# A change to a kernel

A Trainium2 kernel in raw Bass. Each change is traced through the code before it is run; then its result is given, and at the end why.

## The inputs

The reference program's inputs, by name, type and shape:

~~~text
L0_attn_x: float32 [8, 1024, 256]
L0_attn_W_attn: float32 [768, 256]
L0_attn_b_attn: float32 [768]
L0_attn_W_proj: float32 [256, 256]
L0_attn_b_proj: float32 [256]
L0_attn_rel_emb: float32 [32, 16]
L0_ffn_in_proj_w: float32 [768, 256]
L0_ffn_in_proj_b: float32 [768]
L0_ffn_out_proj_w: float32 [256, 256]
L0_ffn_out_proj_b: float32 [256]
L0_ffn_ln1_g: float32 [256]
L0_ffn_ln1_b: float32 [256]
L0_ffn_ln2_g: float32 [256]
L0_ffn_ln2_b: float32 [256]
L0_ffn_wg: float32 [256, 8]
L0_ffn_w1: float32 [8, 256, 1024]
L0_ffn_b1: float32 [8, 1024]
L0_ffn_w2: float32 [8, 1024, 256]
L0_ffn_b2: float32 [8, 256]
~~~

## The kernel

This version passes the check below. Parts that the changes do not touch are left out, as marked.

~~~python
from contextlib import ExitStack
import numpy as np
import concourse.bass as bass
from concourse import mybir
F32 = mybir.dt.float32
BF16 = mybir.dt.bfloat16
I32 = mybir.dt.int32
U32 = mybir.dt.uint32
ALU = mybir.AluOpType
ACT = mybir.ActivationFunctionType
AX = mybir.AxisListType
P = 128
B, T, C = 8, 1024, 256
S = B * T
KB = C // P
TILES = S // P
GT = 4
GW = GT * P
NG = TILES // GT
EPS = 1e-5
FH = 4
FD = C // FH
NE = 8
FF = 1024
CAP = S // NE
AH = 16
AD = C // AH
HG = 4
NHG = AH // HG
QB = T // P
NBUCKET, MAXDIST = 32, 128
BIG = 2.0 ** 100
PITCH = 4 * P
def bucket_starts():
    half = NBUCKET // 2
    d = np.arange(2 * P)
    far = half + (np.log(np.maximum(d, half).astype(np.float32) / np.float32(half) + np.float32(1e-10))
                  / np.float32(np.log(MAXDIST / half)) * np.float32(NBUCKET - half)).astype(np.int32)
    bucket = np.where(d < half, d, np.minimum(far, NBUCKET - 1))
    return [int(np.argmax(bucket == b)) if (bucket == b).any() else None for b in range(NBUCKET)]
class Core:
    def __init__(self, nc, ctx):
        self.nc, self.ctx = nc, ctx
        self.ps = ctx.enter_context(nc.psum_tensor("banks", [P, 8, 512], F32))
        self.tables = ctx.enter_context(nc.semaphore("tables"))
        self.indirect = [ctx.enter_context(nc.semaphore(f"indirect{i}")) for i in range(16)]
        self.past = None
    def keep(self, name, shape, dt=F32):
        return self.ctx.enter_context(self.nc.sbuf_tensor(name, shape, dt))
class Phase(ExitStack):
    def __init__(self, core, name, of=None):
        super().__init__()
        self.core, self.name = core, name
        self.sems, self.held = (of.sems, of.held) if of else ([], ExitStack())
    def sb(self, name, shape, dt=F32):
        return self.enter_context(self.core.nc.sbuf_tensor(f"{self.name}_{name}", shape, dt))
    def sem(self, name):
        sem = self.held.enter_context(self.core.nc.semaphore(f"{self.name}_{name}"))
        self.sems.append(sem)
        return sem
    def block(self):
        self.callback(self._pass)
        return self.enter_context(self.core.nc.Block())
    def clear_past(self):
        if self.core.past:
            for sem in self.core.past.sems:
                self.core.nc.gpsimd.sem_clear(sem)
    def _pass(self):
        if self.core.past:
            self.core.past.held.close()
        self.core.past = self
def wait_apart(eng, sem, value):
    eng.wait_ge(sem, value)
    if not isinstance(value, int):
        eng.nop(nofuse=True)
def row_bcast(ap_1d, n):
    return bass.AP(tensor=ap_1d.tensor, offset=ap_1d.offset, ap=[[0, P], [1, n]])
def each(count, body):
    for g in range(count):
        body(g, g % 2)
def under(g, k):
    return isinstance(g, int) and g < k
def over(ap, count, at):
    return ap.unsqueeze(at).to_broadcast(list(ap.shape[:at]) + [count] + list(ap.shape[at:]))
def prepare(core, d, relrow):
    nc = core.nc
    FB = FF // P
    core.ident = core.keep("ident", [P, P])
    core.identb = core.keep("identb", [P, P], BF16)
    core.mask = core.keep("mask", [P, 4 * P], BF16)
    core.before = core.keep("before", [P, P])
    core.ones = core.keep("ones", [P, P])
    core.winT = core.keep("winT", [P, KB, 3 * C + NE])
    core.woutT = core.keep("woutT", [P, KB, C + NE])
    core.wattnT = core.keep("wattnT", [P, KB, 3 * C])
    core.wprojT = core.keep("wprojT", [P, KB, C])
    core.wg = core.keep("wg", [P, KB, NE])
    core.rows = {k: core.keep("row_" + k, [P, C + NE if k == "ffn_v" else C]) for k in
                 ("ffn_v", "ffn_out", "ln1_g", "ln1_b", "ln2_g", "ln2_b", "attn_v", "proj")}
# ... lines 100 to 105 stand in the diff
    starts = bucket_starts()
    order = [(b, s) for b, s in enumerate(starts) if s is not None]
    with Phase(core, "const") as ph:
        wraw = ph.sb("wraw", [P, 16, C])
        b1raw = ph.sb("b1raw", [NE * FB, P])
        s_b1, s_b1ps, s_b1sb = (ph.sem(x) for x in ("b1", "b1ps", "b1sb"))
        embT = ph.sb("embT", [AH, NBUCKET])
        rel = ph.sb("rel", [AH, NBUCKET])
        line = ph.sb("line", [AH, 2, 3 * P])
        zero = ph.sb("zero", [AH, P])
        col = ph.sb("col", [P, P], I32)
        coli = ph.sb("coli", [P, P], I32)
        colf = ph.sb("colf", [P, P])
        s_w = [ph.sem(f"w{k}") for k in range(4)]
        s_emb, s_rows, s_line = (ph.sem(x) for x in ("emb", "rows", "line"))
        s_pool, s_dve, s_ident, s_tps, s_tsb, s_linesb = (
            ph.sem(x) for x in ("pool", "dve", "ident", "tps", "tsb", "linesb"))
        jobs = []
        for m in range(6):
            jobs.append((m, core.winT, m * P))
        for m in range(2):
            jobs.append((6 + m, core.woutT, m * P))
        for m in range(6):
            jobs.append((8 + m, core.wattnT, m * P))
        for m in range(2):
            jobs.append((14 + m, core.wprojT, m * P))
        block = ph.block()
        @block.sync
        def _(sp):
            with nc.allow_non_contiguous_dma("small transposed loads"):
                sp.dma_start(embT[:, :], d["L0_attn_rel_emb"].rearrange("b h -> h b")).then_inc(s_emb, 16)
                sp.dma_start(core.ffn_qk_b[:, :], d["L0_ffn_in_proj_b"][0:2 * C].rearrange("(j p) -> p j", p=P)).then_inc(s_rows, 16)
                sp.dma_start(core.attn_qk_b[:, :], d["L0_attn_b_attn"][0:2 * C].rearrange("(j p) -> p j", p=P)).then_inc(s_rows, 16)
            for k, (name, at, n) in enumerate((("L0_ffn_in_proj_w", 0, 6), ("L0_ffn_out_proj_w", 6, 2),
                                               ("L0_attn_W_attn", 8, 6), ("L0_attn_W_proj", 14, 2))):
                sp.dma_start(wraw[:, at:at + n, :], d[name].rearrange("(m p) c -> p m c", p=P)).then_inc(s_w[k], 16)
            sp.dma_start(b1raw[:, :], d["L0_ffn_b1"].rearrange("e (k p) -> (e k) p", p=P)).then_inc(s_b1, 16)
            sp.wait_ge(s_linesb, 2)
            sp.dma_start(relrow, line[:, :, :]).then_inc(s_line, 16)
            sp.wait_ge(s_line, 16)
            sp.wait_ge(s_rows, 16 * 11)
        @block.gpsimd
        def _(pool):
            nc.gpsimd.memset(core.ident[:, :], 0.0).then_inc(s_pool, 1)
            nc.gpsimd.memset(core.ones[:, :], 1.0).then_inc(s_pool, 1)
            pool.wait_ge(s_pool, 2)
            nc.gpsimd.affine_select(out=core.ident[:, :], in_=core.ident[:, :], compare_op=ALU.not_equal, fill=1.0,
                                    base=0, pattern=[[-1, P]], channel_multiplier=1).then_inc(s_ident, 1)
            nc.gpsimd.affine_select(out=core.before[:, :], in_=core.ones[:, :], compare_op=ALU.is_gt, fill=0.0,
# ... lines 155 to 160 stand in the diff
            def link(ins):
                n[0] += 1
                ins.then_inc(s_dve, 1)
                dve.wait_ge(s_dve, n[0])
            link(nc.vector.memset(zero[:, :], 0.0))
            dve.wait_ge(s_emb, 16)
            link(nc.vector.tensor_scalar(rel[:, :], embT[:, :], -1.0, embT[:, NBUCKET - 1:NBUCKET], ALU.mult, ALU.add))
            for j, (b, lo) in enumerate(order):
                hi = order[j + 1][1] if j + 1 < len(order) else 2 * P
                w, at = hi - lo, 2 * P - hi
                while w:
                    step = min(w, P)
                    nc.vector.tensor_scalar(line[:, 0, at:at + step], zero[:, 0:step], rel[:, b:b + 1], None, ALU.add)
                    at, w = at + step, w - step
                w, at = hi - lo + (hi == 2 * P), P - 1 + lo
                while w:
                    step = min(w, P)
                    nc.vector.tensor_scalar(line[:, 1, at:at + step], zero[:, 0:step], rel[:, b:b + 1], None, ALU.add)
                    at, w = at + step, w - step
            nc.vector.memset(line[:, 1, 0:P - 1], BIG).then_inc(s_linesb, 1)
            nc.vector.memset(line[:, 0, 2 * P:3 * P], BIG).then_inc(s_linesb, 1)
            dve.wait_ge(s_ident, 2)
            link(nc.vector.tensor_copy(core.identb[:, :], core.ident[:, :]))
            link(nc.vector.tensor_scalar(coli[:, :], col[:, :], 15, None, ALU.bitwise_and))
            link(nc.vector.tensor_copy(colf[:, :], coli[:, :]))
            for h in range(FH):
                link(nc.vector.tensor_scalar(core.mask[:, h * P:(h + 1) * P], colf[:, :], 1.0, -BIG, ALU.min, ALU.mult))
            link(nc.vector.tensor_scalar(core.own[:, :], colf[:, 0:16], 1.0, -1.0, ALU.min, ALU.mult))
            link(nc.vector.tensor_scalar(core.own[:, :], core.own[:, :], 1.0, None, ALU.add))
            dve.wait_ge(s_rows, 16 * 11)
            link(nc.vector.tensor_scalar(core.rows["ln2_g"][:, :], core.rows["ln2_g"][:, :], 0.5, None, ALU.mult))
            link(nc.vector.tensor_scalar(core.rows["ln2_b"][:, :], core.rows["ln2_b"][:, :], 0.5, None, ALU.mult))
            dve.wait_ge(s_b1ps, 1)
            nc.vector.tensor_copy(core.b1T[:, :], core.ps[:, 7, 0:NE * FB]).then_inc(s_b1sb, 1)
        @block.scalar
        def _(act):
            act.dma_start(core.wg[:, :, :], d["L0_ffn_wg"].rearrange("(k p) e -> p k e", p=P)).then_inc(s_rows, 16)
            for dst, src, n in (("ffn_v", d["L0_ffn_in_proj_b"][2 * C:3 * C], C), ("ffn_out", d["L0_ffn_out_proj_b"], C),
                                ("ln1_g", d["L0_ffn_ln1_g"], C), ("ln1_b", d["L0_ffn_ln1_b"], C),
                                ("ln2_g", d["L0_ffn_ln2_g"], C), ("ln2_b", d["L0_ffn_ln2_b"], C),
                                ("attn_v", d["L0_attn_b_attn"][2 * C:3 * C], C), ("proj", d["L0_attn_b_proj"], C)):
                act.dma_start(core.rows[dst][:, 0:n], row_bcast(src, n)).then_inc(s_rows, 16)
            for i, (_, dst, at) in enumerate(jobs):
                act.wait_ge(s_tps, i + 1)
                nc.scalar.copy(dst[:, :, at:at + P],
                               core.ps[:, i % 4, 0:KB * P].rearrange("p (k c) -> p k c", k=KB)).then_inc(s_tsb, 1)
        @block.tensor
        def _(pe):
            pe.wait_ge(s_ident, 1)
            for i, (slot, _, _) in enumerate(jobs):
                if slot in (0, 6, 8, 14):
                    pe.wait_ge(s_w[(0, 6, 8, 14).index(slot)], 16)
                if i >= 4:
                    pe.wait_ge(s_tsb, i - 3)
                for k in range(KB):
                    mm = nc.tensor.transpose(core.ps[:, i % 4, k * P:(k + 1) * P], wraw[:, slot, k * P:(k + 1) * P],
                                             core.ident[:, :])
                mm.then_inc(s_tps, 1)
            pe.wait_ge(s_b1, 16)
            nc.tensor.transpose(core.ps[:, 7, 0:NE * FB], b1raw[:, :], core.ident[0:NE * FB, 0:NE * FB]).then_inc(s_b1ps, 1)
def ffn_attention(core, ph, lend, x, rows, logits, first, tables, early_loads):
    nc = core.nc
    xg = x.rearrange("(p t) c -> p (t c)", p=P)
    rowsg = rows.rearrange("(p t) c -> p t c", p=P)
    wide, kv, xs, ys, back = lend
    CN = C + NE
    LW = P // 16
    xin, xb, xres = (wide.take(2, GT, C) for _ in range(3))
    vv = wide.take(2, GT, CN)
# ... lines 230 to 236 stand in the diff
    gh = wide.take(KB, 2 * NE)
    gc = wide.take(KB, NE)
    cmp = wide.take(2, 2 * FH * LW)
    mx, rsum, rinv = (wide.take(2 * FH) for _ in range(3))
    xst, xmv, xve, xrs, xnm, xnb = (wide.take(GT, 6), wide.take(GT, 2), wide.take(GT), wide.take(GT), wide.take(GT),
                                    wide.take(GT))
    yst, ymv, yve, yrs, ynm, ynb = (wide.take(GT, 6), wide.take(GT, 2), wide.take(GT), wide.take(GT), wide.take(GT),
                                    wide.take(GT))
    qT, kT = kv.take(2, FH // 2, GW), kv.take(2, FH // 2, GW)
    xT = xs.take(2, KB, GW)
    y1 = back.take(2, GT, C)
    s_load = [ph.sem("load0"), ph.sem("load1")]
    s_store = [ph.sem("store0"), ph.sem("store1")]
    s_ahead = [ph.sem("ahead0"), ph.sem("ahead1")]
    s_xb = ph.sem("xb")
    (s_xst, s_xmv, s_xve, s_xrs, s_xnb, s_xn, s_xres, s_xTps, s_xTsb, s_qkps, s_qsb, s_ksb, s_vps, s_vsb) = (
        ph.sem(x) for x in ("xst", "xmv", "xve", "xrs", "xnb", "xn", "xres", "xTps", "xTsb", "qkps", "qsb", "ksb",
                            "vps", "vsb"))
    (s_seed, s_sps, s_cmp, s_mx, s_dif, s_exp, s_rsum, s_rinv, s_pn, s_px, s_pTps, s_pTsb, s_ops, s_osb) = (
        ph.sem(x) for x in ("seed", "sps", "cmp", "mx", "dif", "exp", "rsum", "rinv", "pn", "px", "pTps", "pTsb",
                            "ops", "osb"))
    (s_yps, s_res, s_yst, s_ymv, s_yve, s_yrs, s_ynb, s_yn, s_ymul, s_y1, s_lgsb) = (
        ph.sem(x) for x in ("yps", "res", "yst", "ymv", "yve", "yrs", "ynb", "yn", "ymul", "y1", "lgsb"))
    s_back, s_wback, s_cols, s_gh, s_sums, s_centred, s_gc, s_gps, s_gate = (ph.sem(x) for x in (
        "back", "wback", "cols", "gh", "sums", "centred", "gc", "gps", "gate"))
    bank = [core.ps[:, i, :] for i in range(8)]
    TR, QK, VA, SA, PT, OO = 0, 1, 2, 4, 6, 7
    QK_ORDER = (2, 3, 0, 1)
    pairv = core.ps[:, VA:VA + 2, :]
    pairs = core.ps[:, SA:SA + 2, :]
    def exist(n):
        return not under(n, 1), not isinstance(n, int) or n < NG - 1, not isinstance(n, int) or n < NG - 2
    def sync(sp):
        def store(n, u):
            sp.wait_ge(s_y1, n + 1)
            sp.dma_start(rowsg[:, bass.ds(n * GT, GT), 0:C], y1[:, u, :, :]).then_inc(s_store[u], 16)
        def ahead(n, u):
            sp.wait_ge(s_xb, n + 1)
            sp.dma_start(rowsg[:, bass.ds(n * GT, GT), C:2 * C], xb[:, u, :, :]).then_inc(s_ahead[u], 16)
        def body(n, u):
            if not under(n, 2):
                sp.wait_ge(s_xres, n - 1)
                sp.wait_ge(s_xTps, 2 * n - 2)
            sp.dma_start(xin[:, u, :, :].rearrange("p t c -> p (t c)"),
                         xg[:, bass.ds(n * GT * C, GT * C)]).then_inc(s_load[u], 16)
            if not under(n, 1):
                ahead(n - 1, 1 - u)
            if not under(n, 4):
                store(n - 4, u)
            if n == NG - 1:
                early_loads(sp)
            if first and 2 <= n < 2 + len(tables):
                sp.dma_start(*tables[n - 2]).then_inc(core.tables, 16)
        each(NG, body)
        ahead(NG - 1, (NG - 1) % 2)
        for n in range(NG - 4, NG):
            store(n, n % 2)
        for u in range(2):
            sp.wait_ge(s_store[u], 16 * (NG // 2))
            sp.wait_ge(s_ahead[u], 16 * (NG // 2))
    def tensor(pe):
        def gate_weights():
            for i, row in enumerate(("ln1_g", "ln1_b", "ffn_out")):
                for k in range(KB):
                    nc.tensor.matmul(bank[OO][:, 2 * i + k:2 * i + k + 1], core.rows[row][:, k * P:(k + 1) * P],
                                     core.ident[:, 0:1], start=True, stop=True)
            for k in range(KB):
                for j in range(KB):
                    mm = nc.tensor.transpose(bank[PT][:, (2 * k + j) * P:(2 * k + j + 1) * P],
                                             core.woutT[:, j, k * P:(k + 1) * P], core.ident[:, :])
            mm.then_inc(s_back, 1)
            pe.wait_ge(s_gh, 4)
            for k in range(KB):
                mm = nc.tensor.matmul(bank[VA][:, 0:2 * NE], core.ones[:, :], gh[:, k, :], start=(k == 0),
                                      stop=(k == KB - 1))
            mm.then_inc(s_sums, 1)
            pe.wait_ge(s_wback, 1)
            pe.wait_ge(s_centred, 1)
            for j in range(KB):
                for k in range(KB):
# ... lines 317 to 347 left out
        def project_v(n, u, h):
# ... lines 349 to 353 left out
            for t in (2 * h, 2 * h + 1):
                for k in range(KB):
                    mm = nc.tensor.matmul(bank[VA + t % 2][:, 0:CN], xT[:, u, k, t * P:(t + 1) * P],
# ... lines 357 to 391 left out
        def project_out(n, h, last):
# ... lines 393 to 399 left out
            for t in (2 * h, 2 * h + 1):
                for k in range(KB):
                    mm = nc.tensor.matmul(bank[VA + t % 2][:, 0:CN], oT[:, k, t * P:(t + 1) * P],
# ... lines 403 to 420 left out
        def body(n, u):
            prev, nxt, nxt2 = exist(n)
# ... lines 423 to 451 left out
    def scalar(act):
# ... lines 453 to 459 left out
        def y_norm(n, u):
            act.wait_ge(s_ynb, n + 1)
            if not under(n, 2):
                act.wait_ge(s_store[u], (n - u) * 8)
            for t in range(GT):
                ins = nc.scalar.activation(y1[:, u, t, :], res[:, t, :], ACT.Identity, bias=ynb[:, t:t + 1],
                                           scale=yrs[:, t:t + 1])
            ins.then_inc(s_yn, 1)
        def seed(q):
            act.wait_ge(s_cmp, q)
            nc.scalar.copy(pairs, over(core.mask[:, :], 2, 1)).then_inc(s_seed, 1)
        def exps(q):
            act.wait_ge(s_dif, q + 1)
            nc.scalar.activation(cmp[:, q % 2, :], cmp[:, q % 2, :], ACT.Exp).then_inc(s_exp, 1)
        def xT_out(n, u, k):
            act.wait_ge(s_xTps, 2 * n + k + 1)
            if not under(n, 2):
                act.wait_ge(s_qkps, 4 * n - 4)
                act.wait_ge(s_vps, 2 * n - 2)
            nc.scalar.copy(xT[:, u, k, :], bank[TR]).then_inc(s_xTsb, 1)
        def k_out(n, u, i):
            j = QK_ORDER[i]
            act.wait_ge(s_qkps, 4 * n + i + 1)
            if not under(n, 2):
                act.wait_ge(s_sps, 2 * n - 2)
            nc.scalar.activation(kT[:, u, j - 2, :], bank[QK], ACT.Identity, bias=core.ffn_qk_b[:, j:j + 1],
                                 scale=1.0).then_inc(s_ksb, 1)
        def o_out(n, t):
            act.wait_ge(s_ops, 4 * n + t + 1)
            if not under(n, 1):
                act.wait_ge(s_yps, 2 * n - 1 + t // 2)
            nc.scalar.copy(oT[:, :, t * P:(t + 1) * P], bank[OO][:, 0:KB * P].rearrange(
                "p (k c) -> p k c", k=KB)).then_inc(s_osb, 1)
        if first:
            act.wait_ge(s_back, 1)
            nc.scalar.copy(wback[:, :, :].rearrange("p k c -> p (k c)"), bank[PT]).then_inc(s_wback, 1)
        x_norm(0, 0)
        xT_out(0, 0, 0)
        xT_out(0, 0, 1)
        k_out(0, 0, 0)
        k_out(0, 0, 1)
        x_norm(1, 1)
        xT_out(1, 1, 0)
        seed(1)
        exps(0)
        xT_out(1, 1, 1)
        seed(2)
        exps(1)
        def body(n, u):
            prev, nxt, nxt2 = exist(n)
            if nxt:
                k_out(n + 1, 1 - u, 0)
                k_out(n + 1, 1 - u, 1)
            if prev:
                y_norm(n - 1, 1 - u)
            o_out(n, 0)
            o_out(n, 1)
            if nxt2:
                x_norm(n + 2, u)
            o_out(n, 2)
            if nxt:
                seed(2 * n + 3)
                exps(2 * n + 2)
            o_out(n, 3)
            if nxt2:
                xT_out(n + 2, u, 0)
                xT_out(n + 2, u, 1)
                seed(2 * n + 4)
            if nxt:
                exps(2 * n + 3)
        each(NG, body)
        y_norm(NG - 1, (NG - 1) % 2)
    def vector(dve):
        def x_stats(n, u):
            dve.wait_ge(s_load[u], (n - u) * 8 + 16)
            for t in range(GT):
                ins = nc.vector.bn_stats(xst[:, t, :], xin[:, u, t, :])
            ins.then_inc(s_xst, 1)
            wait_apart(dve, s_xst, n + 1)
            if not under(n, 1):
                dve.wait_ge(s_xnb, n)
            for t in range(GT):
# ... lines 542 to 549 stand in the diff
                ins = nc.vector.bn_stats(yst[:, t, :], res[:, t, :])
            ins.then_inc(s_yst, 1)
            wait_apart(dve, s_yst, n + 1)
            if not under(n, 1):
                dve.wait_ge(s_ynb, n)
            for t in range(GT):
# ... lines 556 to 563 stand in the diff
                dve.wait_ge(s_px, 2 * q - 2)
            nc.vector.tensor_reduce(cmp[:, q % 2, :].rearrange("p (b x) -> p b x", b=2),
                                    pairs.rearrange("p b (x i) -> p b x i", i=16), AX.X, ALU.max).then_inc(s_cmp, 1)
            dve.wait_ge(s_cmp, q + 1)
            pair = cmp[:, q % 2, :].rearrange("p (h l) -> p h l", l=LW)
            nc.vector.tensor_reduce(mx[:, :], pair, AX.X, ALU.max).then_inc(s_mx, 1)
            dve.wait_ge(s_mx, q + 1)
            nc.vector.tensor_tensor(pair, pair, over(mx[:, :], LW, 2), ALU.subtract).then_inc(s_dif, 1)
        def normalise(q):
            pair = cmp[:, q % 2, :].rearrange("p (h l) -> p h l", l=LW)
            dve.wait_ge(s_exp, q + 1)
            nc.vector.tensor_reduce(rsum[:, :], pair, AX.X, ALU.add).then_inc(s_rsum, 1)
            dve.wait_ge(s_rsum, q + 1)
            nc.vector.reciprocal(rinv[:, :], rsum[:, :]).then_inc(s_rinv, 1)
            dve.wait_ge(s_rinv, q + 1)
            nc.vector.tensor_tensor(pair, pair, over(rinv[:, :], LW, 2), ALU.mult).then_inc(s_pn, 1)
        def pT_out(n, t):
            dve.wait_ge(s_pTps, 4 * n + t + 1)
            if not (under(n, 1) and t < 1):
                dve.wait_ge(s_ops, 4 * n + t)
            nc.vector.tensor_copy(probT[:, :], bank[PT]).then_inc(s_pTsb, 1)
        def q_out(n, u, j):
            dve.wait_ge(s_qkps, 4 * n + QK_ORDER.index(j) + 1)
            if not under(n, 2):
                dve.wait_ge(s_sps, 2 * n - 2)
            nc.vector.tensor_scalar(qT[:, u, j, :], bank[QK], core.ffn_qk_b[:, j:j + 1], FD ** -0.5,
                                    ALU.add, ALU.mult).then_inc(s_qsb, 1)
        def v_out(n, u, h):
            dve.wait_ge(s_vps, 2 * n + h + 1)
            if not under(n, 2):
                dve.wait_ge(s_ops, 4 * n - 4)
            nc.vector.tensor_tensor(vv[:, u, 2 * h:2 * h + 2, :], pairv[:, :, 0:CN],
                                    over(core.rows["ffn_v"][:, :], 2, 1), ALU.add).then_inc(s_vsb, 1)
        def y_out(n, u, h):
            dve.wait_ge(s_yps, 2 * n + h + 1)
            dve.wait_ge(s_xres, n + 1)
            if not under(n, 1):
# ... lines 601 to 615 stand in the diff
            dve.wait_ge(s_back, 1)
            nc.vector.tensor_copy(cols[:, :], bank[OO][:, 0:6]).then_inc(s_cols, 1)
            dve.wait_ge(s_cols, 1)
            for i in range(2):
                for k in range(KB):
                    nc.vector.tensor_scalar(gh[:, k, i * NE:(i + 1) * NE], core.wg[:, k, :], cols[:, 2 * i + k:2 * i + k + 1],
                                            None, ALU.mult).then_inc(s_gh, 1)
            dve.wait_ge(s_gh, 4)
            dve.wait_ge(s_sums, 1)
            nc.vector.tensor_copy(core.gate_row[:, :], bank[VA][:, NE:2 * NE])
            for k in range(KB):
                ins = nc.vector.scalar_tensor_tensor(out=core.winT[:, k, 3 * C:3 * C + NE], in0=bank[VA][:, 0:NE],
                                                     scalar=-1.0 / C, in1=gh[:, k, 0:NE], op0=ALU.mult, op1=ALU.add)
            ins.then_inc(s_centred, 1)
            dve.wait_ge(s_centred, 1)
            for k in range(KB):
                ins = nc.vector.tensor_scalar(gc[:, k, :], core.winT[:, k, 3 * C:3 * C + NE], cols[:, 4 + k:5 + k],
                                              None, ALU.mult)
            ins.then_inc(s_gc, 1)
            dve.wait_ge(s_gps, 1)
            nc.vector.tensor_copy(core.woutT[:, :, C:CN], bank[QK][:, 0:KB * NE].rearrange("p (k e) -> p k e", k=KB))
            nc.vector.tensor_copy(core.rows["ffn_v"][:, C:CN], bank[VA + 1][:, 0:NE]).then_inc(s_gate, 1)
        x_stats(0, 0)
        if first:
            gate_weights()
            dve.wait_ge(s_gate, 1)
        x_stats(1, 1)
        v_out(0, 0, 0)
        q_out(0, 0, 0)
        q_out(0, 0, 1)
        own_scores(0)
        normalise(0)
        own_scores(1)
        def body(n, u):
            prev, nxt, nxt2 = exist(n)
            if prev:
                y_out(n - 1, 1 - u, 1)
            normalise(2 * n + 1)
            if prev:
                y_stats(n - 1)
# ... lines 656 to 670 stand in the diff
                own_scores(2 * n + 2)
                v_out(n + 1, 1 - u, 0)
                normalise(2 * n + 2)
                own_scores(2 * n + 3)
# ... lines 675 to 681 stand in the diff
            if not under(n, 1):
                pool.wait_ge(s_xn, n)
            nc.gpsimd.tensor_tensor(xrs[:, :], xve[:, :], core.mhalf[:, :], ALU.pow).then_inc(s_xrs, 1)
            pool.wait_ge(s_xrs, n + 1)
            nc.gpsimd.tensor_tensor(xnb[:, :], xnm[:, :], xrs[:, :], ALU.mult).then_inc(s_xnb, 1)
        def y_rstd(n):
            pool.wait_ge(s_yve, n + 1)
            if not under(n, 1):
                pool.wait_ge(s_lgsb, n)
                pool.wait_ge(s_yn, n)
            nc.gpsimd.tensor_tensor(yrs[:, :], yve[:, :], core.mhalf[:, :], ALU.pow).then_inc(s_yrs, 1)
            pool.wait_ge(s_yrs, n + 1)
            nc.gpsimd.tensor_tensor(ynb[:, :], ynm[:, :], yrs[:, :], ALU.mult).then_inc(s_ynb, 1)
        def y_scale(n, u):
            pool.wait_ge(s_yn, n + 1)
            nc.gpsimd.tensor_tensor(y1[:, u, :, :], y1[:, u, :, :], over(core.rows["ln1_g"][:, :], GT, 1),
                                    ALU.mult).then_inc(s_ymul, 1)
        def y_shift(n, u):
            pool.wait_ge(s_ymul, n + 1)
            nc.gpsimd.tensor_tensor(y1[:, u, :, :], y1[:, u, :, :], over(core.rows["ln1_b"][:, :], GT, 1),
                                    ALU.add).then_inc(s_y1, 1)
        def x_bias(n, u):
            pool.wait_ge(s_xn, n + 1)
            if not under(n, 2):
                pool.wait_ge(s_res, 2 * (n - 1))
            nc.gpsimd.tensor_tensor(xres[:, u, :, :], xin[:, u, :, :], over(core.rows["ffn_out"][:, :], GT, 1),
                                    ALU.add).then_inc(s_xres, 1)
        def x_ahead(n, u):
            pool.wait_ge(s_load[u], (n - u) * 8 + 16)
            if not under(n, 2):
                pool.wait_ge(s_ahead[u], (n - u) * 8)
            nc.gpsimd.tensor_tensor(xb[:, u, :, :], xin[:, u, :, :], over(core.rows["ln2_b"][:, :], GT, 1),
                                    ALU.add).then_inc(s_xb, 1)
        def spread(n, t):
            pool.wait_ge(s_pn, 2 * n + t // 2 + 1)
            if not (under(n, 1) and t < 2):
                pool.wait_ge(s_pTps, 4 * n + t - 1)
            mine = cmp[:, t // 2, :].rearrange("p (b t x) -> p b t x", b=2, t=2)[:, :, t % 2, :]
            wide_own = over(over(core.own[:, :], FH // 2 * LW, 1), 2, 1)
            nc.gpsimd.tensor_tensor(prob[:, t % 2, :, :].rearrange("p (b j) (l i) -> p b (j l) i", b=2, i=16),
                                    over(mine, 16, 3), wide_own, ALU.mult).then_inc(s_px, 1)
        x_ahead(0, 0)
        x_rstd(0)
        x_ahead(1, 1)
        x_rstd(1)
        x_bias(0, 0)
        ph.clear_past()
        spread(0, 0)
        spread(0, 1)
        def body(n, u):
            prev, nxt, nxt2 = exist(n)
            spread(n, 2)
            if prev:
                y_rstd(n - 1)
            if nxt2:
                x_ahead(n + 2, u)
            spread(n, 3)
            if nxt2:
                x_rstd(n + 2)
            if nxt:
                x_bias(n + 1, 1 - u)
            if prev:
                y_scale(n - 1, 1 - u)
                y_shift(n - 1, 1 - u)
            if nxt:
                spread(n + 1, 0)
                spread(n + 1, 1)
        each(NG, body)
        y_rstd(NG - 1)
        y_scale(NG - 1, (NG - 1) % 2)
        y_shift(NG - 1, (NG - 1) % 2)
    def over_yet(eng):
        eng.wait_ge(s_lgsb, NG)
    def stored(eng, u):
        eng.wait_ge(s_store[u], 16 * (NG // 2))
        eng.wait_ge(s_ahead[u], 16 * (NG // 2))
    return sync, tensor, scalar, vector, gpsimd, over_yet, stored
class Lent:
    def __init__(self, flat):
        self.flat, self.at = flat, 0
    def take(self, *shape):
        n, names = int(np.prod(shape)), "abc"[:len(shape)]
        at, self.at = self.at, self.at + n
        return self.flat[:, at:at + n].rearrange(f"p ({' '.join(names)}) -> p {' '.join(names)}",
                                                 **dict(zip(names, shape)))
def ffn(core, name, x, rows, d, w12d, b12d, out, turn, tables):
# ... lines 768 to 771 left out
    with Phase(core, name) as ph:
# ... lines 773 to 775 left out
        mx, se, first, keep, loc, rank, drop, dscan, t2, t3 = (tile(n, TILES) for n in (
            "mx", "se", "first", "keep", "loc", "rank", "drop", "dscan", "t2", "t3"))
# ... lines 778 to 1110 left out
        def _(dve):
# ... lines 1112 to 1119 left out
            link(V.tensor_scalar(ebase[:, :], eidx[:, :], float(CAP), None, ALU.mult))
# ... lines 1121 to 1130 left out
            link(V.tensor_scalar(cand[:, :, :], dif[:, :, :], 0.0, -float(NE), ALU.is_ge, ALU.mult))
# ... lines 1132 to 1135 left out
            for e in range(NE):
                V.tensor_tensor_scan(scan[:, e, :], onest[:, :], hot[:, e, :], 0.0, ALU.mult, ALU.add)
# ... lines 1138 to 1143 left out
            link(V.tensor_tensor(a3[:, :, :], a3[:, :, :], hot[:, :, :], ALU.mult))
            link(V.tensor_reduce(loc[:, :], a3[:, :, :].rearrange("p e t -> p t e"), AX.X, ALU.add))
            link(V.tensor_scalar(loc[:, :], loc[:, :], -1.0, None, ALU.add))
            link(V.tensor_scalar(keep[:, :], loc[:, :], float(CAP), None, ALU.is_lt))
            link(V.tensor_scalar(drop[:, :], keep[:, :], -1.0, 1.0, ALU.mult, ALU.add))
            link(V.tensor_tensor_scan(dscan[:, :], onest[:, :], drop[:, :], 0.0, ALU.mult, ALU.add))
            V.tensor_copy(rowtot[:, NE:NE + 1], dscan[:, TILES - 1:TILES]).then_inc(s_drt, 1)
            link(V.tensor_scalar(cnt[:, :], tot[:, :], float(CAP), None, ALU.min))
            link(V.tensor_scalar(free[:, :], cnt[:, :], -1.0, float(CAP), ALU.mult, ALU.add))
            link(V.tensor_tensor_scan(fend[:, :], onest[:, 0:NE], free[:, :], 0.0, ALU.mult, ALU.add))
# ... lines 1154 to 1161 left out
            link(V.tensor_tensor(gate[:, :], se[:, :], keep[:, :], ALU.mult))
# ... lines 1163 to 1166 left out
            link(V.tensor_tensor(a3[:, :, :], a3[:, :, :], over(step[:, :], TILES, 2), ALU.mult))
            link(V.tensor_reduce(t2[:, :], a3[:, :, :].rearrange("p e t -> p t e"), AX.X, ALU.add))
            link(V.tensor_tensor(t2[:, :], t2[:, :], rank[:, :], ALU.add))
            link(V.tensor_tensor(t2[:, :], t2[:, :], drop[:, :], ALU.mult))
            link(V.scalar_tensor_tensor(out=t3[:, :], in0=first[:, :], scalar=float(CAP), in1=loc[:, :],
                                        op0=ALU.mult, op1=ALU.add))
            link(V.tensor_tensor(t3[:, :], t3[:, :], keep[:, :], ALU.mult))
# ... lines 1174 to 1181 left out
            for q in range(CHUNKS):
# ... lines 1183 to 1188 left out
                V.tensor_tensor(ona[:, q, :, 0:TILES], ona[:, q, :, TILES:2 * TILES], over(number[:, at], TILES, 2),
                                ALU.mult).then_inc(s_onm, 1)
                if q in MINE:
                    dve.wait_ge(s_onm, q + 1)
                    V.tensor_tensor(ona[:, q, :, TILES:2 * TILES], ona[:, q, :, TILES:2 * TILES], over(gate[:, at], TILES, 2),
                                    ALU.mult).then_inc(s_mine, 1)
# ... lines 1195 to 1200 left out
            def bias_product(e):
# ... lines 1202 to 1207 left out
                V.tensor_scalar(acc[:, e % 2, :], w2[e % 4][:, 0, :], core.b1T[:, e * FB:e * FB + 1], None, ALU.mult).then_inc(s_chain, 1)
                for fb in range(1, FB):
                    dve.wait_ge(s_chain, e * (FB - 1) + fb)
                    V.scalar_tensor_tensor(out=acc[:, e % 2, :], in0=w2[e % 4][:, fb, :],
                                           scalar=core.b1T[:, e * FB + fb:e * FB + fb + 1], in1=acc[:, e % 2, :],
                                           op0=ALU.mult, op1=ALU.add).then_inc(s_chain if fb < FB - 1 else s_acc, 1)
# ... lines 1214 to 1220 left out
            def sums(n, u):
                got(dve, n, u)
                wait_apart(dve, s_zps, 2 * n + 1)
                for h in range(2):
                    if h:
                        wait_apart(dve, s_zps, 2 * n + 2)
                    for t in (2 * h, 2 * h + 1):
                        ins = nc.vector.scalar_tensor_tensor(
                            out=row(n, t, 0, C), in0=bank[4 + 2 * u + h][:, (t % 2) * C:(t % 2 + 1) * C],
                            scalar=gates[:, n * GT + t:n * GT + t + 1], in1=row(n, t, 0, C), op0=ALU.mult, op1=ALU.add)
# ... lines 1231 to 1240 left out
                nc.vector.tensor_scalar(ve[:, u, :], mv[:, u, :, 1], EPS, None, ALU.add).then_inc(s_ve, 1)
            def factors(n, u):
# ... lines 1243 to 1247 left out
                nc.vector.scalar_tensor_tensor(out=nb[:, u, :], in0=mv[:, u, :, 0], scalar=-1.0,
                                               in1=rs[:, u, :], op0=ALU.mult, op1=ALU.mult).then_inc(s_rs, 1)
            def scale(n):
                wait_apart(dve, s_norm, n + 1)
                nc.vector.tensor_tensor(all_rows(n, 0, C), all_rows(n, 0, C), over(core.rows["ln2_g"][:, :], GT, 1),
                                        ALU.mult).then_inc(s_scaled, 1)
# ... lines 1254 to 1265 left out
def attention_qkv(core, x, qd, kd, vall):
    nc = core.nc
    rows = x.rearrange("(g t p) c -> g p t c", p=P, t=GT)
    with Phase(core, "qkv") as ph:
# ... lines 1270 to 1273 left out
        xst, xmv, xve, xrs = ph.sb("xst", [P, GT, 6]), ph.sb("xmv", [P, GT, 2]), ph.sb("xve", [P, GT]), ph.sb("xrs", [P, GT])
        s_load = [ph.sem("load0"), ph.sem("load1")]
        s_store = [ph.sem(f"store{j}") for j in range(4)]
        (s_xst, s_xmv, s_xve, s_xrs, s_xn, s_tps, s_tsb0, s_tsb1, s_qkps, s_f, s_hi, s_r, s_mid, s_lo, s_vps, s_vsb) = (
            ph.sem(x) for x in ("xst", "xmv", "xve", "xrs", "xn", "tps", "tsb0", "tsb1", "qkps", "f", "hi", "r",
# ... lines 1279 to 1365 left out
        def _(dve):
            def x_stats(n, u):
# ... lines 1368 to 1372 left out
                for t in range(GT):
                    ins = nc.vector.bn_aggr(xmv[:, t, :], xst[:, t, :])
                ins.then_inc(s_xmv, 1)
                dve.wait_ge(s_xmv, n + 1)
                nc.vector.tensor_scalar(xve[:, :], xmv[:, :, 1], EPS, None, ALU.add).then_inc(s_xve, 1)
            def x_norm(n, u):
                dve.wait_ge(s_xrs, n + 1)
                for t in range(GT):
                    ins = nc.vector.tensor_scalar(xin[:, u, t, :], xin[:, u, t, :], xmv[:, t, 0:1], xrs[:, t:t + 1],
                                                  ALU.subtract, ALU.mult)
                ins.then_inc(s_xn, 1)
            def value(n, j):
# ... lines 1385 to 1387 left out
                nc.vector.tensor_scalar(f[:, j, :], bank[QK[j]], core.attn_qk_b[:, j:j + 1],
                                        -(AD ** -0.5) if j < 2 else 1.0, ALU.add, ALU.mult).then_inc(s_f, 1)
# ... lines 1390 to 1427 left out
        def _(pool):
            def x_rstd(n):
                pool.wait_ge(s_xve, n + 1)
                nc.gpsimd.tensor_tensor(xrs[:, :], xve[:, :], core.mhalf[:, :], ALU.pow).then_inc(s_xrs, 1)
# ... lines 1432 to 1462 left out
def attention_core(core, qd, kd, neard, neardT, lowd, vall):
# ... lines 1464 to 1486 left out
    with Phase(core, "attn") as ph:
# ... lines 1488 to 1577 left out
        def _(pe):
# ... lines 1579 to 1656 left out
            def body(n, u):
                nxt, prev = not last(n), not under(n, 1)
# ... lines 1659 to 1669 left out
                if prev:
# ... lines 1671 to 1690 left out
                if prev:
# ... lines 1692 to 1776 left out
        def _(act):
# ... lines 1778 to 1804 left out
            def body(n, u):
                nxt, prev = not last(n), not under(n, 1)
# ... lines 1807 to 1811 left out
                if prev:
# ... lines 1813 to 1870 left out
        def _(dve):
# ... lines 1872 to 1888 left out
            def finish(n, half, k):
# ... lines 1890 to 1893 left out
                nc.vector.tensor_tensor(
# ... lines 1895 to 1897 left out
                    over(rinv[:, half, :, :].rearrange("p i h -> p (i h)"), AD, 2), ALU.mult).then_inc(s_fin[half], 1)
# ... lines 1899 to 2078 left out
        core = Core(nc, ctx)
# ... lines 2080 to 2108 left out
~~~

## The check

Each version is built for the chip and then run in the instruction-level simulator with its race detector on. The run must end, and the outputs must be finite and agree with the reference within bounds. A version can fail by a data race, a semaphore race, a deadlock, NaN or inf, wrong values, a read of memory that it has not written, or a refusal by the build. The simulator fills memory that was never written with NaN and refuses most reads of bytes that still belong to an earlier tile.

## Change 1, to the kernel above

~~~diff
--- before.py
+++ after.py
@@ -100,6 +100,8 @@
     core.ffn_qk_b = core.keep("ffn_qk_b", [P, 4])
     core.attn_qk_b = core.keep("attn_qk_b", [P, 4])
     core.mhalf = core.keep("mhalf", [P, GT])
+    core.minus = core.keep("minus", [P, GT])
+    core.eps = core.keep("eps", [P, GT])
     core.gate_row = core.keep("gate_row", [P, NE])
     core.own = core.keep("own", [P, 16])
     core.b1T = core.keep("b1T", [P, NE * FB])
@@ -155,6 +157,8 @@
                                     base=0, pattern=[[1, P]], channel_multiplier=-1).then_inc(s_pool, 1)
             nc.gpsimd.iota(col[:, :], pattern=[[1, P]], base=P, channel_multiplier=-1).then_inc(s_ident, 1)
             nc.gpsimd.memset(core.mhalf[:, :], -0.5).then_inc(s_pool, 1)
+            nc.gpsimd.memset(core.minus[:, :], -1.0).then_inc(s_pool, 1)
+            nc.gpsimd.memset(core.eps[:, :], EPS).then_inc(s_pool, 1)
         @block.vector
         def _(dve):
             n = [0]
@@ -230,7 +234,7 @@
     prob = wide.take(2, FH, P)
     oT = wide.take(KB, GW)
     res = wide.take(GT, C)
-    lg = wide.take(GT, NE)
+    lg = wide.take(2, GT, NE)
     probT = wide.take(FH * P)
     wback = wide.take(KB, C)
     cols = wide.take(6)
@@ -542,8 +546,8 @@
                 ins = nc.vector.bn_aggr(xmv[:, t, :], xst[:, t, :])
             ins.then_inc(s_xmv, 1)
             dve.wait_ge(s_xmv, n + 1)
-            nc.vector.tensor_scalar(xnm[:, :], xmv[:, :, 0], -1.0, None, ALU.mult)
-            nc.vector.tensor_scalar(xve[:, :], xmv[:, :, 1], EPS, None, ALU.add).then_inc(s_xve, 1)
+            nc.vector.tensor_tensor(xnm[:, :], xmv[:, :, 0], core.minus[:, :], ALU.mult)
+            nc.vector.tensor_tensor(xve[:, :], xmv[:, :, 1], core.eps[:, :], ALU.add).then_inc(s_xve, 1)
         def y_stats(n):
             dve.wait_ge(s_res, 2 * n + 2)
             for t in range(GT):
@@ -556,8 +560,8 @@
                 ins = nc.vector.bn_aggr(ymv[:, t, :], yst[:, t, :])
             ins.then_inc(s_ymv, 1)
             dve.wait_ge(s_ymv, n + 1)
-            nc.vector.tensor_scalar(ynm[:, :], ymv[:, :, 0], -1.0, None, ALU.mult)
-            nc.vector.tensor_scalar(yve[:, :], ymv[:, :, 1], EPS, None, ALU.add).then_inc(s_yve, 1)
+            nc.vector.tensor_tensor(ynm[:, :], ymv[:, :, 0], core.minus[:, :], ALU.mult)
+            nc.vector.tensor_tensor(yve[:, :], ymv[:, :, 1], core.eps[:, :], ALU.add).then_inc(s_yve, 1)
         def own_scores(q):
             dve.wait_ge(s_sps, q + 1)
             if q >= 2:
@@ -601,15 +605,15 @@
                 dve.wait_ge(s_yn, n)
             nc.vector.tensor_tensor(res[:, 2 * h:2 * h + 2, :], pairv[:, :, 0:C],
                                     xres[:, u, 2 * h:2 * h + 2, :], ALU.add)
-            nc.vector.tensor_tensor(lg[:, 2 * h:2 * h + 2, :], pairv[:, :, C:CN],
+            nc.vector.tensor_tensor(lg[:, u, 2 * h:2 * h + 2, :], pairv[:, :, C:CN],
                                     vv[:, u, 2 * h:2 * h + 2, C:CN], ALU.add).then_inc(s_res, 1)
-        def logits_out(n):
+        def logits_out(n, u):
             dve.wait_ge(s_yrs, n + 1)
             dve.wait_ge(s_res, 2 * n + 2)
             for t in range(GT):
                 ins = nc.vector.scalar_tensor_tensor(
                     out=logits[:, bass.ds(n * GT + t, 1), :].rearrange("p t e -> p (t e)"),
-                    in0=lg[:, t, :], scalar=yrs[:, t:t + 1], in1=core.gate_row[:, :],
+                    in0=lg[:, u, t, :], scalar=yrs[:, t:t + 1], in1=core.gate_row[:, :],
                     op0=ALU.mult, op1=ALU.add)
             ins.then_inc(s_lgsb, 1)
         def gate_weights():
@@ -656,15 +660,15 @@
             pT_out(n, 0)
             if nxt2:
                 x_stats(n + 2, u)
+            pT_out(n, 1)
             v_out(n, u, 1)
-            if prev:
-                logits_out(n - 1)
-            pT_out(n, 1)
             if nxt:
                 q_out(n + 1, 1 - u, 0)
             pT_out(n, 2)
             if nxt:
                 q_out(n + 1, 1 - u, 1)
+            if prev:
+                logits_out(n - 1, 1 - u)
             y_out(n, u, 0)
             pT_out(n, 3)
             if nxt:
@@ -675,7 +679,7 @@
         each(NG, body)
         y_out(NG - 1, (NG - 1) % 2, 1)
         y_stats(NG - 1)
-        logits_out(NG - 1)
+        logits_out(NG - 1, (NG - 1) % 2)
     def gpsimd(pool):
         def x_rstd(n):
             pool.wait_ge(s_xve, n + 1)
~~~

### Trace

1. The hunks in order.
- Hunk 1: two new kept SBUF tensors, `core.minus` and `core.eps`, `[P, GT]` fp32.
- Hunk 2: two GpSimd memsets fill them, each adding 1 to `s_pool`.
- Hunk 3: `lg` grows from `(GT, NE)` to `(2, GT, NE)` inside the lent buffer `wide`; every later `wide.take` moves up.
- Hunk 4: `x_stats` forms `xnm`, `xve` by `tensor_tensor` with `minus`, `eps`; `s_xve` unchanged.
- Hunk 5: the same in `y_stats` for `ynm`, `yve`, `s_yve`.
- Hunk 6: `y_out` writes `lg[:, u, ...]`; `logits_out(n, u)` reads `lg[:, u, t, :]`.
- Hunk 7: in the vector body `pT_out(n, 1)` moves ahead of `v_out(n, u, 1)`; `logits_out(n - 1, 1 - u)` moves after `q_out(n + 1, 1 - u, 1)`. Touches banks PT=6, VA=2,3, QK=1 and `s_pTps`, `s_pTsb`, `s_vps`, `s_vsb`, `s_lgsb`.
- Hunk 8: the tail call passes `(NG - 1) % 2`.

2. New constants. They are written in the "const" phase and read in a later phase's block. Can an extra increment fool a wait? The only printed wait is `pool.wait_ge(s_pool, 2)`, which stands on the same queue before the new memsets are issued, so only the `ident` and `ones` memsets can meet it. The count rises from 4 to 6 with no reader. `s_pool` is cleared by `clear_past` on GpSimd in the next phase, after the block has closed. The first read is in `x_stats(0, 0)` on VectorE, across the block's end. How that end orders engines is builder code not printed; `core.mask` and the halved `ln2_b` row cross the same boundary between engines with no wait of their own, which is a support and not a proof. Neighbouring memsets write different tensors.

3. Operands of the four `tensor_tensor` calls. `xmv[:, :, 0]` is `[128, 4]` with step 2, `core.minus[:, :]` is `[128, 4]`; all fp32, SBUF, start partition 0, so both inputs start in one quadrant. Values: mean × −1 and variance + EPS as before. The read of `xmv` follows `dve.wait_ge(s_xmv, n + 1)`; overwriting `xnm` is still behind `dve.wait_ge(s_xnb, n)`. Two SBUF inputs contend with GpSimd reads, which costs time only.

4. Space. The constants hold 2 × 16 = 32 bytes of data a partition. `lg` grows from 32 to 64 floats. The takes of `wide` in floats: 6144 (`xin`, `xb`, `xres`) + 2112 + 1024 + 1024 + 1024 + 64 + 512 + 512 + 6 + 32 + 16 + 128 + 24 + 48 + 48 = 12718, formerly 12686. Does `flat` hold 12718? Its size is set in left-out lines of `ffn`, so this cannot be closed; a buffer that is lent from another use is not sized by these takes in any printed line.

5. `lg` indices. NG = 16, u = n % 2. `y_out(n, u, 0)` in body n writes rows 0:2 of `lg[:, u]`; `y_out(n - 1, 1 - u, 1)` in body n writes rows 2:4 of slot (n−1)%2. `logits_out(n - 1, 1 - u)` reads slot (n−1)%2. Trip 1: group 0, slot 0, written in bodies 0 and 1, read after `s_res >= 2`. Trip 8: group 7, slot 1, `s_res >= 16`. Tail: group 15, slot 1, `s_res >= 32`, reached by 16 × 2 increments. Each read finds all four rows written.

6. Overwrite after read on VectorE. `logits_out(n - 1)` now stands directly before `y_out(n, u, 0)` with no wait on `s_lgsb`. Does that write hit what is being read? The read is slot 1−u and the write slot u, so the bytes differ. Slot 1−u is next written by `y_out(n + 1, 1 - u, 0)` in body n+1. Before it, in that body, `logits_out(n)` waits `s_yrs >= n + 1`; that increment comes from `y_rstd(n)`, which first waits `pool.wait_ge(s_lgsb, n)`, the count reached when `logits_out(n - 1)` completes. The order is closed through GpSimd. For n = 1: `y_out(2, 0, 0)` follows `s_yrs >= 2`, which follows `s_lgsb >= 1`. The same line guards `yrs` against overwrite.

7. Does the later `logits_out` close a cycle? It waits `s_yrs >= n` from `y_rstd(n - 1)` in GpSimd's body n. That needs `s_yve >= n` (`y_stats(n - 1)`, early in vector body n), `s_lgsb >= n - 1` (vector body n−1), `s_yn >= n - 1` (scalar body n−1), and `spread(n, 2)` ahead of it. The wait stood earlier before, and a later wait is only easier to meet. The increment comes later: its printed waiters are `y_rstd(n)` in GpSimd's body n+1 and `over_yet` at 16. Everything VectorE needs in body n before the new position (`s_pTps >= 4n + 3`, `s_qkps` for group n+1, `s_ops >= 4n + 2`) rests on GpSimd work up to `spread(n, 2)` or `spread(n, 3)`, which precedes body n+1. The gate matmul columns are folded into banks VA, and no printed TensorE line waits on `s_lgsb`. The final count is 15 in the bodies plus 1 in the tail, 16.

8. The swap. `pT_out(n, 1)` waits `s_pTps >= 4n + 2` and `s_ops >= 4n + 1` before `v_out(n, u, 1)` raises `s_vsb` to 2n+2. Can TensorE need that count first? `v_out(n, u, 1)` writes `vv[:, u, 2:4]`, tiles 2 and 3. The output of tile 0 needs `vv` row 0, from `v_out(n, u, 0)` in the previous body, and the transpose of tile 1 needs `spread(n, 1)` from GpSimd's previous body. A cycle arises only if TensorE queues a user of banks 2,3 or of tiles 2,3 ahead of those two. `project_out(n, 0)` reuses banks 2,3 but needs `oT` of tile 1, itself after `pT_out(n, 1)`, so it stands later. The TensorE body and its waits are left out. Counts of `s_pTsb` and `s_vsb` keep their own order, so each still counts the same copies. `probT` is guarded by `s_ops`, bank 6 by `s_pTps`, banks 2,3 by `s_vps >= 2n + 2`.

9. Neighbours after the swap. `pT_out(n, 1)` follows `x_stats(n + 2, u)` and shares no buffer with it. `q_out(n + 1, 1 - u, 0)` follows `v_out`, bank 1 into `qT`, disjoint from `vv`. No wait was removed: `logits_out` carries both of its waits along. Its wait on `s_yrs` no longer precedes `pT_out(n, 1)`, `pT_out(n, 2)` or the `q_out` calls, none of which touch a y buffer.

10. Weighing. No printed line shows a race, a bad count or an illegal operand. Two points rest on left-out lines: the size of `wide` (a build refusal if short by up to 32 floats) and TensorE's order around `s_vsb` (a deadlock). The riskiest new access is `y_out`'s write to `lg[:, u]` beside the moved read, closed by the slot index and by `pool.wait_ge(s_lgsb, n)`. The version is expected to pass.

Verdict before the run: it passes the check (chance of passing: 80 in 100).

### Result

The version passed the check. It also gave the right result on a Trainium2 chip.

## Why change 1 passed

A near version failed with a data race:

~~~text
RaceCondition: Single-core race (core 0)
WRITE(ffn1_xs) without proper synchronization with prior op READ(ffn1_xs) which is DVE instruction #195, but this WRITE is only synchronized with DVE instructions through #192.
Prior Instruction I-5496 : DVE TensorScalarPtr wait:S[ffn1_a_res]>=2 out=[dt.float32@ffn1_logits_set:[[512, 128], [1, 8]]] in=[dt.float32@ffn1_xs_set+11328:[[32768, 128], [1, 8]], dt.float32@ffn1_xs_set+12674:[[32768, 128], [1, 1]], dt.float32@gate_row_set:[[8, 128], [1, 8]]] op0=AluOpType.mult reverse0=False op1=AluOpType.add reverse1=False apply_transpose=False is_tensor_scalar_addr=False is_scalar_tensor_tensor=True is_tensor_tensor_scan=False negate_second_output=False 
[cut]
~~~

From that version to this one:

~~~diff
--- before.py
+++ after.py
@@ -235,5 +235,5 @@
     oT = wide.take(KB, GW)
     res = wide.take(GT, C)
-    lg = wide.take(GT, NE)
+    lg = wide.take(2, GT, NE)
     probT = wide.take(FH * P)
     wback = wide.take(KB, C)
@@ -606,7 +606,7 @@
             nc.vector.tensor_tensor(res[:, 2 * h:2 * h + 2, :], pairv[:, :, 0:C],
                                     xres[:, u, 2 * h:2 * h + 2, :], ALU.add)
-            nc.vector.tensor_tensor(lg[:, 2 * h:2 * h + 2, :], pairv[:, :, C:CN],
+            nc.vector.tensor_tensor(lg[:, u, 2 * h:2 * h + 2, :], pairv[:, :, C:CN],
                                     vv[:, u, 2 * h:2 * h + 2, C:CN], ALU.add).then_inc(s_res, 1)
-        def logits_out(n):
+        def logits_out(n, u):
             dve.wait_ge(s_yrs, n + 1)
             dve.wait_ge(s_res, 2 * n + 2)
@@ -614,5 +614,5 @@
                 ins = nc.vector.scalar_tensor_tensor(
                     out=logits[:, bass.ds(n * GT + t, 1), :].rearrange("p t e -> p (t e)"),
-                    in0=lg[:, t, :], scalar=yrs[:, t:t + 1], in1=core.gate_row[:, :],
+                    in0=lg[:, u, t, :], scalar=yrs[:, t:t + 1], in1=core.gate_row[:, :],
                     op0=ALU.mult, op1=ALU.add)
             ins.then_inc(s_lgsb, 1)
@@ -669,5 +669,5 @@
                 q_out(n + 1, 1 - u, 1)
             if prev:
-                logits_out(n - 1)
+                logits_out(n - 1, 1 - u)
             y_out(n, u, 0)
             pT_out(n, 3)
@@ -680,5 +680,5 @@
         y_out(NG - 1, (NG - 1) % 2, 1)
         y_stats(NG - 1)
-        logits_out(NG - 1)
+        logits_out(NG - 1, (NG - 1) % 2)
     def gpsimd(pool):
         def x_rstd(n):
~~~

The exposed place is `lg`. The change puts `logits_out(n - 1, …)` directly before `y_out(n, u, 0)` on VectorE, with no wait on `s_lgsb` between them.

In the near version `lg` had one slot. The prior access, I-5496, is the first `scalar_tensor_tensor` of `logits_out(0)`: it waits `ffn1_a_res>=2`, reads offset 11328 (6144 + 2112 + 3 × 1024, where `lg` starts) and takes its scalar at 12674 (`yrs`). The write is cut from the message; the printed lines leave `y_out(1, 1, 0)` writing `lg[:, 0:2]`: it is the next writer of those bytes, the next write of `yrs` stands behind `pool.wait_ge(s_lgsb, n)`, and the two versions differ only in the slots of `lg`.

The rule comes from the message: on VectorE a write after a read of the same bytes needs synchronization that covers the read (#195), and here it reached only #192. The Trainium skill ("VectorE: DVE Perf Modes") measures only the read-after-write hazard; no run of the near version on a chip is shown.

With `lg = wide.take(2, GT, NE)`, the read uses slot `1 - u` and the write slot `u`. The slot that was read is rewritten in body n+1, behind `dve.wait_ge(s_yrs, n + 1)`, and `y_rstd(n)` raises `s_yrs` only after `pool.wait_ge(s_lgsb, n)`.

The original kernel also had one slot. There `pT_out(n, 1)` followed the read, and `y_out`'s wait on `s_yps` likely covered it through left-out TensorE lines.

The trace in hindsight. Step 6 decided it: the slots differ, and the chain through `s_yrs` and `s_lgsb` orders the reuse, which is the place where the near version raced. The sums of step 4 (12686 before, 12718 after) recount, and the message's offsets 11328 and 12674 fit the old layout.

Four steps rested on unseen code: step 2 on how a block's end orders engines, step 4 on the size of `wide`, and steps 7 and 8 on TensorE's left-out body. The pass settles them for this version: the 12718 floats fit, the constants were written before their first read, and neither the swap nor the moved `logits_out` deadlocked.

To carry over. When a read is moved so that it stands just before a write to the same buffer on the same engine, check that the two touch different slots, or that a semaphore chain from the read's completion reaches the write or an explicit drain stands between them. Then follow the chain that guards the slot's next reuse.
